# A change to a kernel

A Trainium2 kernel in raw Bass. Each change is traced through the code before it is run; then its result is given, and at the end why.

## The inputs

From the reference program:

~~~python
kernel_name = 'mk_adj_resnorm_d1_adj_r2_788ee5'
_drawn_inputs = setup_inputs
def setup_inputs(seed: int=0):
    np.random.seed(seed)
    _w = jnp.asarray
    def _rec_inputs():
        import jax
        import jax.numpy as jnp
        _gk = jax.random.key(seed)
        x = -0.0002422 + 1 * jax.random.normal(jax.random.fold_in(_gk, 1), (32, 256, 512), jnp.float32)
        _a = jax.random.bernoulli(jax.random.fold_in(_gk, 2), 0.0625, (32, 256, 256))
        adj = _a.astype(jnp.int32)
        return (x, adj)
    x, adj = _rec_inputs()
    def _L0_gnn_setup():
        import jax, jax.numpy as jnp
        import numpy as np
        IN_DIM = 512
        OUT_DIM = 512
        BATCH = 128
        NUM_OBJS = 100
        key = jax.random.key(seed)
        k1, k2, k3, k4, k5 = jax.random.split(key, 5)
        stdv = 1.0 / np.sqrt(OUT_DIM)
        feature = jax.random.normal(k1, (BATCH, NUM_OBJS, IN_DIM), dtype=jnp.float32)
        graph = jax.random.randint(k2, (BATCH, NUM_OBJS, NUM_OBJS), 0, 2, dtype=jnp.int32)
        weight = jax.random.uniform(k3, (IN_DIM, OUT_DIM), dtype=jnp.float32, minval=-stdv, maxval=stdv)
        wq = jax.random.uniform(k4, (IN_DIM, OUT_DIM), dtype=jnp.float32, minval=-stdv, maxval=stdv)
        wk = jax.random.uniform(k5, (IN_DIM, OUT_DIM), dtype=jnp.float32, minval=-stdv, maxval=stdv)
        return {'feature': feature, 'graph': graph, 'weight': weight, 'wq': wq, 'wk': wk}
    _L0_gnn_all = _L0_gnn_setup()
    _L0_gnn_in = {k: v for k, v in _L0_gnn_all.items() if k in ('weight', 'wq', 'wk')}
    del _L0_gnn_all
    return {'x': x, 'adj': adj, 'L0_gnn_weight': _L0_gnn_in['weight'], 'L0_gnn_wq': _L0_gnn_in['wq'], 'L0_gnn_wk': _L0_gnn_in['wk']}
def setup_inputs(seed=0):
    import zlib
    import numpy as np
    out = dict(_drawn_inputs(seed))
    spreads = {}
    factors = {}
    for name, (base, spread) in spreads.items():
        noise = np.random.default_rng([zlib.crc32(name.encode()), seed]).standard_normal(out[name].shape)
        drawn = base * np.exp(spread * noise) if base else spread * noise
        out[name] = jnp.asarray(drawn.astype(out[name].dtype))
    for name, factor in factors.items():
        out[name] = (out[name] * factor).astype(out[name].dtype)
    return out
~~~

## The kernel

This version passes the check below. Parts that the changes do not touch are left out, as marked.

~~~python
from contextlib import ExitStack
import concourse.bass as bass
from concourse import mybir
ALU = mybir.AluOpType
ACT = mybir.ActivationFunctionType
F32 = mybir.dt.float32
F32R = mybir.dt.float32r
I32 = mybir.dt.int32
P = 128
EPS = 1e-5
P1, P7, P6, P5, P2, P3, P4 = range(7)
HALVES = 14
DONE = {(P2, 0): 1, (P1, 0): 2, (P1, 1): 3, (P7, 0): 4, (P6, 0): 5, (P6, 1): 6, (P7, 1): 7, (P5, 0): 8,
        (P5, 1): 9, (P2, 1): 10, (P3, 0): 11, (P3, 1): 12, (P4, 0): 13, (P4, 1): 14}
COPIES = 6
SUMS = 3
A11, A12, A21, A22 = range(4)
A_ORDER = (A11, A21, A12, A22)
S1, S2, S3, S4 = range(4)
S_ORDER = (S3, S2, S1, S4)
B11, B12, B21, B22, T1, T2, T3, D4 = range(8)
W_ORDER = (T1, T3, T2, D4)
G_PLACE = {B11: 0, B21: 1, B22: 2, T1: 3, T2: 4, T3: 5, D4: 6}
def gnn_resnorm(nc: bass.Bass, x, x_t, adj_t, w, wq_t, wk_t, out):
    B, N, D = x.shape
    PAIRS = B // 2
    K = D // P
    M = N // P
    R = 2 * M
    assert D == 512 and 2 * N == 512 and PAIRS % 2 == 0 and PAIRS >= 4 and K == R
# ... lines 31 to 35 left out
    with ExitStack() as ctx:
        def sb(name, shape, dt=F32):
            return ctx.enter_context(nc.sbuf_tensor(name, shape, dt))
        def bank(name):
            return ctx.enter_context(nc.psum_tensor(name, [P, 2, N], F32))
        def sem(name):
            return ctx.enter_context(nc.semaphore(name))
# ... lines 43 to 52 left out
        xn = sb("xn", [P, 2, R, D])
# ... lines 54 to 57 left out
        v_hi = sb("v_hi", [P, R, 2, N], F32R)
        v_lo = sb("v_lo", [P, R, 2, N], F32R)
        soft = sb("soft", [P, R, N])
        p_hi = sb("p_hi", [P, R, N], F32R)
        p_lo = sb("p_lo", [P, R, N], F32R)
        squares = sb("squares", [P, D])
        g_hi = sb("g_hi", [P, 7, 2, N], F32R)
        g_lo = sb("g_lo", [P, 7, 2, N], F32R)
        w_hi = sb("w_hi", [P, 8, 2, N], F32R)
        w_lo = sb("w_lo", [P, 8, 2, N], F32R)
        neg_mean = sb("neg_mean", [P, R])
        square_sum = sb("square_sum", [P, R])
        var_eps = sb("var_eps", [P, R])
        rstd = sb("rstd", [P, R])
        minus_half = sb("minus_half", [P, R])
        c1, c2, c3, c22, c11, c21 = (parts[:, i] for i in range(6))
        w_raw, wq_raw = xn[:, 1], xn[:, 0]
        wk_raw = parts[:, 0:4].rearrange("q k j n -> q k (j n)")
        wq_hi, wq_lo = t_hi, t_lo
        wk_hi, wk_lo = a_hi[:, 1], a_lo[:, 1]
        def raw_block(raw, b):
            h, j = b // 2, b % 2
            return raw[:, 2 * h:2 * h + 2, j * N:(j + 1) * N]
        b12 = parts[:, 0]
        def quarter(x, k):
            return x[:, k // 2::2, k % 2]
        def g_sum(b):
            return xn[:, 0, b - T1].rearrange("q (j n) -> q j n", j=2)
        def w_sum(b):
            return raw_block(w_raw, {T1: B11, T2: B22, T3: B12, D4: B21}[b])
        chain = ctx.enter_context(nc.psum_tensor("chain", [P, 2, 2, N], F32))
        bank_y, bank_z = bank("bank_y"), bank("bank_z")
        chain_t, chain_v = chain[:, :, 0], chain[:, :, 1]
        ring = [chain[:, 0], chain[:, 1], bank_y[:], bank_z[:]]
        o_bank = [bank(f"o_bank{i}") for i in range(4)]
        s_bank, g_bank = o_bank[:2], o_bank
        x0_loaded = [sem(f"x0_loaded{k}") for k in range(4)]
        w_loaded = [sem(f"w_loaded{k}") for k in range(K)]
        wq_loaded = [sem(f"wq_loaded{k}") for k in range(K)]
        wk_loaded = [sem(f"wk_loaded{k}") for k in range(K)]
        xt_loaded, zeros_ready = sem("xt_loaded"), sem("zeros_ready")
        xn_loaded = [sem(f"xn_loaded{s}") for s in range(2)]
        adj_loaded = [sem(f"adj_loaded{s}") for s in range(2)]
        y_stored = [sem(f"y_stored{s}") for s in range(2)]
        w0_hi_ready, w_hi_ready, w_lo_ready = sem("w0_hi_ready"), sem("w_hi_ready"), sem("w_lo_ready")
        wt_summed, wt_hi_ready, wt_lo_ready = sem("wt_summed"), sem("wt_hi_ready"), sem("wt_lo_ready")
        qk_hi_ready, qk_lo_ready = sem("qk_hi_ready"), sem("qk_lo_ready")
        g_filled, g_hi_ready, g_lo_ready = sem("g_filled"), sem("g_hi_ready"), sem("g_lo_ready")
        b12_copied = sem("b12_copied")
        gt_summed, gt_hi_ready, gt_lo_ready = sem("gt_summed"), sem("gt_hi_ready"), sem("gt_lo_ready")
        a_hi_ready, a_lo_ready = sem("a_hi_ready"), sem("a_lo_ready")
        x_summed, s_hi_ready, s_lo_ready = sem("x_summed"), sem("s_hi_ready"), sem("s_lo_ready")
        filled, copied, summed = sem("filled"), sem("copied"), sem("summed")
        t0_filled, t_hi_ready, t_lo_ready = sem("t0_filled"), sem("t_hi_ready"), sem("t_lo_ready")
        v0_filled, v_hi_ready, v_lo_ready = sem("v0_filled"), sem("v_hi_ready"), sem("v_lo_ready")
        s_filled, o_filled = sem("s_filled"), sem("o_filled")
        masked, max_ready, exp_ready = sem("masked"), sem("max_ready"), sem("exp_ready")
        inv_ready, p_hi_ready, p_lo_ready = sem("inv_ready"), sem("p_hi_ready"), sem("p_lo_ready")
        added, mean_ready, squared = sem("added"), sem("mean_ready"), sem("squared")
        half_ready, var_ready, rstd_ready, normed = (
            sem("half_ready"), sem("var_ready"), sem("rstd_ready"), sem("normed"))
        def t_matrix(p):
            return 2 * p - 2
        def v_matrix(p):
            return 2 * p - 1
        block = ctx.enter_context(nc.Block())
        @block.sync
        def _(sp):
            def load_xt(p, second=False):
                if not second:
                    sp.wait_ge(x_summed, 4 * p - 4)
                sp.wait_ge(a_lo_ready, 4 * p)
                sp.dma_start(xt[:], x_t[p].rearrange("q (u k n) -> q u k n", u=4, k=2)).then_inc(xt_loaded, 16)
            def load_adj(p, slot):
                sp.dma_start(adj[:, slot], adj_t[p].rearrange("q (r n) -> q r n", r=R)).then_inc(adj_loaded[slot], 16)
            def load_xn(p, slot):
                sp.dma_start(xn[:, slot], x_rows[p]).then_inc(xn_loaded[slot], 16)
            def step(p, slot, stored, more=2):
                if more >= 2:
                    load_xt(p + 2)
                    sp.wait_ge(masked, 2 * p + 2)
                    load_adj(p + 2, slot)
                sp.wait_ge(normed, R * p)
                sp.dma_start(out_rows[p - 1], xn[:, 1 - slot]).then_inc(y_stored[1 - slot], 16)
                if more >= 1:
                    sp.wait_ge(y_stored[1 - slot], 16 * stored)
                    load_xn(p + 1, 1 - slot)
            x0 = x_t[0].rearrange("q (u k n) -> q u k n", u=4, k=2)
            for k in range(K):
                sp.dma_start(quarter(xt, k), quarter(x0, k)).then_inc(x0_loaded[k], 16)
                sp.dma_start(w_raw[:, k], w_rows[:, k]).then_inc(w_loaded[k], 16)
            for k in range(K):
                sp.dma_start(wq_raw[:, k], wq_rows[:, k]).then_inc(wq_loaded[k], 16)
                sp.dma_start(wk_raw[:, k], wk_rows[:, k]).then_inc(wk_loaded[k], 16)
            load_xt(1, second=True)
            load_adj(0, 0)
            load_adj(1, 1)
            sp.wait_ge(gt_lo_ready, 4)
            load_xn(0, 0)
            load_xt(2)
            sp.wait_ge(wt_lo_ready, 4)
            load_xn(1, 1)
            sp.wait_ge(masked, 2)
            load_adj(2, 0)
            step(1, 1, 1)
            step(2, 0, 1)
            with sp.Fori(1, PAIRS // 2 - 2) as i:
                step(2 * i + 1, 1, i + 1)
                step(2 * i + 2, 0, i + 1)
            step(PAIRS - 3, 1, PAIRS // 2 - 1)
            step(PAIRS - 2, 0, PAIRS // 2 - 1, more=1)
            step(PAIRS - 1, 1, PAIRS // 2, more=0)
            for r in range(R):
                sp.wait_ge(normed, R * (PAIRS - 1) + r + 1)
                sp.dma_start(out_rows[PAIRS - 1][:, r], xn[:, 1, r]).then_inc(y_stored[1], 16)
            sp.wait_ge(y_stored[0], 16 * (PAIRS // 2))
            sp.wait_ge(y_stored[1], 16 * (PAIRS // 2 - 1 + R))
        @block.tensor
        def _(pe):
            def add_chunk(dst, a, b, first, last, shared=False):
                nc.tensor.matmul(dst, a[0], b[0], start=first, stop=False, skip_group_check=shared)
                nc.tensor.matmul(dst, a[0], b[1], start=False, stop=False, skip_group_check=shared)
                return nc.tensor.matmul(dst, a[1], b[0], start=False, stop=last, skip_group_check=shared)
            LEFT = {P1: A11, P2: A12, P4: A22, P6: S2, P5: S1, P7: S3, P3: S4}
            RIGHT = {P1: B11, P2: B21, P4: D4, P6: T2, P5: T1, P7: T3, P3: B22}
            def opens(i, c):
                return i in (P1, P2) or (i, c) == (P7, 0)
            def closes(i):
                return i in (P2, P3, P4)
            def left_parts(i, slot):
                u = LEFT[i]
                if i in (P1, P2, P4):
                    return a_hi[:, slot, u], a_lo[:, slot, u]
                return s_hi[:, u], s_lo[:, u]
            def t_half(i, c, slot, to):
                xh, xl = left_parts(i, slot)
                b, cols = G_PLACE[RIGHT[i]], slice(c * P, (c + 1) * P)
                for k in range(2):
                    last = add_chunk(to[:, c], (g_hi[:, b, k, cols], g_lo[:, b, k, cols]),
                                     (xh[:, k], xl[:, k]), k == 0 and opens(i, c), k == 1 and closes(i), i != P2)
                last.then_inc(filled, 1)
            def v_half(i, c, slot, to):
                xh, xl = left_parts(i, slot)
                b, rows = RIGHT[i], slice(c * P, (c + 1) * P)
                for k in range(2):
                    last = add_chunk(to[:, c], (xh[:, k, rows], xl[:, k, rows]),
                                     (w_hi[:, b, k], w_lo[:, b, k]), k == 0 and opens(i, c), k == 1 and closes(i), i != P2)
                last.then_inc(filled, 1)
            def copy_taken(m, n):
                pe.wait_ge(copied, COPIES * m + n)
            def sum_taken(m, n):
                pe.wait_ge(summed, SUMS * m + n)
            def x_split(p, n):
                pe.wait_ge(a_lo_ready, 4 * p + n)
            def xs_split(p, n):
                pe.wait_ge(s_lo_ready, 4 * p - 4 + n)
            def fill_t(p, slot, first=False):
                m = t_matrix(p)
                if first:
                    pe.wait_ge(gt_lo_ready, 4)
                else:
                    sum_taken(m - 1, 2)
                x_split(p, 3)
                t_half(P2, 0, slot, bank_z)
                if not first:
                    pe.wait_ge(v_lo_ready, 4 * p - 2)
                t_half(P1, 0, slot, chain_t)
                t_half(P1, 1, slot, chain_t)
                if not first:
                    sum_taken(m - 1, 3)
                xs_split(p, 1)
                t_half(P7, 0, slot, bank_y)
                copy_taken(m, 1)
                xs_split(p, 2)
                t_half(P6, 0, slot, chain_t)
                copy_taken(m, 2)
                t_half(P6, 1, slot, chain_t)
                t_half(P7, 1, slot, bank_y)
                copy_taken(m, 3)
                xs_split(p, 3)
                t_half(P5, 0, slot, chain_t)
                copy_taken(m, 4)
                t_half(P5, 1, slot, chain_t)
                t_half(P2, 1, slot, bank_z)
                copy_taken(m, 5)
                xs_split(p, 4)
                t_half(P3, 0, slot, chain_t)
                copy_taken(m, 6)
                t_half(P3, 1, slot, chain_t)
                sum_taken(m, 1)
                x_split(p, 4)
                t_half(P4, 0, slot, bank_y)
                t_half(P4, 1, slot, bank_y)
# ... lines 251 to 275 left out
            def v0_parts(r, k):
                a, rows = (r // M) * 2 + k // 2, slice(r % M * P, (r % M + 1) * P)
                b, kk = k // 2 * 2, k % 2
                return ((a_hi[:, 0, a, kk, rows], a_lo[:, 0, a, kk, rows]),
                        (w_hi[:, b:b + 2, kk], w_lo[:, b:b + 2, kk]))
# ... lines 281 to 298 left out
            def fill_last_of_first_v():
                pe.wait_ge(gt_summed, 8)
                for k in range(K):
                    left, right = v0_parts(R - 1, k)
                    last = add_chunk(o_bank[3][:], left, right, k == 0, k == K - 1)
                last.then_inc(v0_filled, 1)
            def g_chunk(j, k):
                half, cols = j // 2, slice(j % 2 * P, (j % 2 + 1) * P)
                return add_chunk(g_bank[j][:], (wq_hi[:, k, half, cols], wq_lo[:, k, half, cols]),
                                 (wk_hi[:, k], wk_lo[:, k]), k == 0, k == K - 1)
            def fill_g():
                for k in range(K):
                    pe.wait_ge(qk_lo_ready, 2 * k + 2)
                    for j in range(2):
                        last = g_chunk(j, k)
                        if k == K - 1:
                            last.then_inc(g_filled, 1)
                for j in range(2, K):
                    for k in range(K):
                        last = g_chunk(j, k)
                    last.then_inc(g_filled, 1)
            def g_parts(k, j):
                kk, cols = k % 2, slice(j % 2 * P, (j % 2 + 1) * P)
                if k < 2 and j >= 2:
                    return p_hi[:, kk, cols], p_lo[:, kk, cols]
                b = G_PLACE[k // 2 * 2 + j // 2]
                return g_hi[:, b, kk, cols], g_lo[:, b, kk, cols]
            def fill_first_t():
                for k in range(K):
                    pe.wait_ge(g_lo_ready, (2, 4, 5, 6)[k])
                    h, kk = k // 2, k % 2
                    for j in range(K):
                        if k == 0 and j < R - 1:
                            pe.wait_ge(v_lo_ready, j + 1)
                        last = add_chunk(ring[j], g_parts(k, j), (a_hi[:, 0, h::2, kk], a_lo[:, 0, h::2, kk]),
                                         k == 0, k == K - 1)
                        if k == K - 1:
                            last.then_inc(t0_filled, 1)
            def fill_s(p, slot, first=False):
                for g in range(2):
                    pe.wait_ge(t_lo_ready, 4 if first else 4 * p + 3 + g)
                    if not first:
                        pe.wait_ge(added, R * p - R + g + 1)
                    for m in range(M):
                        rows = slice(m * P, (m + 1) * P)
                        for k in range(K):
                            u = 2 * g + k // 2
                            last = add_chunk(s_bank[g][:, m],
                                             (a_hi[:, slot, u, k % 2, rows], a_lo[:, slot, u, k % 2, rows]),
                                             (t_hi[:, u, k % 2], t_lo[:, u, k % 2]), k == 0, k == K - 1)
                    last.then_inc(s_filled, 1)
            def fill_o(p, first=False, last=False):
                for g in range(2):
                    pe.wait_ge(p_lo_ready, R * p + M * g + M)
                    if first:
                        pe.wait_ge(v_lo_ready, 4)
                    else:
                        pe.wait_ge(v_lo_ready, R * p + (2 if last and g == 0 else 3 + g))
                    for n in range(M):
                        rows = slice(n * P, (n + 1) * P)
                        for m in range(M):
                            t = g * M + m
                            last = add_chunk(o_bank[g * M + n][:], (p_hi[:, t, rows], p_lo[:, t, rows]),
                                             (v_hi[:, t], v_lo[:, t]), m == 0, m == M - 1)
                        last.then_inc(o_filled, 1)
            def step(p, slot, first=False):
                fill_t(p, slot, first)
                fill_o(p - 1, first)
                fill_s(p, slot)
                fill_v(p, slot, first)
            pe.wait_ge(zeros_ready, 1)
            for _ in range(7):
                nc.tensor.matmul(o_bank[1][:], s_hi[:, 0, 0, 0:P], s_hi[:, 0], start=True, stop=True)
            fill_first_v()
            fill_g()
            fill_first_t()
            fill_last_of_first_v()
            fill_s(0, 0, first=True)
            step(1, 1, first=True)
            step(2, 0)
            with pe.Fori(1, PAIRS // 2 - 1) as i:
                step(2 * i + 1, 1)
                step(2 * i + 2, 0)
            step(PAIRS - 1, 1)
            fill_o(PAIRS - 1, last=True)
        @block.scalar
        def _(act):
            def split_a(p, slot, k):
                if k == 0:
                    act.wait_ge(xt_loaded, 16 * p)
                a = A_ORDER[k]
                nc.scalar.copy(a_hi[:, slot, a], xt[:, a]).then_inc(a_hi_ready, 1)
            def split_s(p, s, first=False):
                act.wait_ge(x_summed, 4 * p - 4 + s + 1)
                if not first:
                    used_by = {S3: P7, S2: P6, S1: P5, S4: P3}[s]
                    act.wait_ge(filled, HALVES * v_matrix(p - 1) + DONE[used_by, 1])
                nc.scalar.copy(s_hi[:, s], xs[:, s]).then_inc(s_hi_ready, 1)
            def copy_part(m, i, c, src, dst, reader, first=False):
                if not first:
                    act.wait_ge(summed, SUMS * (m - 1) + reader)
                act.wait_ge(filled, HALVES * m + DONE[i, c])
                nc.scalar.copy(dst[:, c], src[:, c]).then_inc(copied, 1)
            def copy_p1(m, src, first=False):
                copy_part(m, P1, 0, src, c1, 2, first)
                copy_part(m, P1, 1, src, c1, 2, first)
            def copy_p6(m, src, first=False):
                copy_part(m, P6, 0, src, c2, 3, first)
                copy_part(m, P6, 1, src, c2, 3, first)
            def copy_p5(m, src, first=False):
                copy_part(m, P5, 0, src, c3, 1, first)
                copy_part(m, P5, 1, src, c3, 1, first)
            def split_t(p, u):
                m = t_matrix(p)
                if u == A12:
                    act.wait_ge(filled, HALVES * m + DONE[P3, 1])
                    whole = chain_t
                else:
                    act.wait_ge(summed, SUMS * m + {A22: 1, A11: 2, A21: 3}[u])
                    whole = {A22: c22, A11: c11, A21: c21}[u]
                nc.scalar.copy(t_hi[:, u], whole).then_inc(t_hi_ready, 1)
            def split_v(p, u):
                m = v_matrix(p)
                if u == A12:
                    act.wait_ge(filled, HALVES * m + DONE[P3, 1])
                    whole = chain_v
                else:
                    act.wait_ge(summed, SUMS * m + {A22: 1, A11: 2, A21: 3}[u])
                    whole = {A22: c22, A11: c11, A21: c21}[u]
                g, j = u // 2, u % 2
                nc.scalar.copy(v_hi[:, M * g:M * g + M, j], whole).then_inc(v_hi_ready, 1)
            def exponent(p, r):
                act.wait_ge(max_ready, R * p + r + 1)
                nc.scalar.activation(soft[:, r], soft[:, r], ACT.Exp, bias=neg_max[:, r:r + 1],
                                     scale=-1.0, accum_out=exp_sum[:, r:r + 1]).then_inc(exp_ready, 1)
            def split_p(p, r):
                if r == 0:
                    act.wait_ge(inv_ready, p + 1)
                nc.scalar.activation(p_hi[:, r], soft[:, r], ACT.Copy,
                                     scale=inv_sum[:, r:r + 1]).then_inc(p_hi_ready, 1)
            def centred_squares(p, slot, r, by_tile=False):
                if by_tile:
                    act.wait_ge(mean_ready, p + 1 + r)
                elif r == 0:
                    act.wait_ge(mean_ready, p + 1)
                if by_tile or r > 0:
                    act.wait_ge(squared, R * p + r)
                nc.scalar.activation(squares[:], xn[:, slot, r], ACT.Square, bias=neg_mean[:, r:r + 1],
                                     accum_out=square_sum[:, r:r + 1]).then_inc(squared, 1)
            def step(p, slot, more=True, first=False):
                m = t_matrix(p)
                copy_p1(m, chain_t, first)
                split_p(p - 1, 0)
                copy_p6(m, chain_t, first)
                split_p(p - 1, 1)
                copy_p5(m, chain_t, first)
                split_p(p - 1, 2)
                act.wait_ge(s_filled, 2 * p)
                split_t(p, A22)
                split_p(p - 1, 3)
                split_t(p, A11)
                split_t(p, A12)
                if more:
                    split_a(p + 1, 1 - slot, 0)
                split_t(p, A21)
                if more:
                    for k in range(1, 4):
                        split_a(p + 1, 1 - slot, k)
                for r in range(R):
                    centred_squares(p - 1, 1 - slot, r)
                exponent(p, 0)
                exponent(p, 1)
                m = v_matrix(p)
                copy_p1(m, chain_v)
                exponent(p, 2)
                copy_p6(m, chain_v)
                exponent(p, 3)
                copy_p5(m, chain_v)
                if more:
                    split_s(p + 1, S3)
                    split_s(p + 1, S2)
                else:
                    split_p(p, 0)
                    split_p(p, 1)
                act.wait_ge(o_filled, R * p)
                if more:
                    split_v(p, A22)
                    split_s(p + 1, S1)
                    split_v(p, A12)
                    split_v(p, A11)
                    split_s(p + 1, S4)
                    split_v(p, A21)
                else:
                    split_v(p, A12)
                    split_v(p, A11)
                    split_p(p, 2)
                    split_v(p, A22)
                    split_p(p, 3)
                    split_v(p, A21)
            def split_first_v(r):
                act.wait_ge(v0_filled, r + 1)
                nc.scalar.copy(v_hi[:, r], ring[r] if r < R - 1 else o_bank[3][:]).then_inc(v_hi_ready, 1)
            def split_g(j):
                act.wait_ge(g_filled, j + 1)
                if j < 2:
                    nc.scalar.mul(g_hi[:, G_PLACE[B11], j], g_bank[j][:, 0], -1.0).then_inc(g_hi_ready, 1)
                    nc.scalar.mul(p_hi[:, j], g_bank[j][:, 1], -1.0).then_inc(g_hi_ready, 1)
                    if j == 0:
                        act.wait_ge(qk_lo_ready, 2 * K)
                    nc.scalar.mul(b12[:, j], g_bank[j][:, 1], -1.0).then_inc(b12_copied, 1)
                else:
                    b = G_PLACE[B21]
                    nc.scalar.mul(g_hi[:, b:b + 2, j - 2], g_bank[j][:], -1.0).then_inc(g_hi_ready, 1)
            def split_gt(b):
                act.wait_ge(gt_summed, 2 * (b - T1) + 2)
                nc.scalar.copy(g_hi[:, G_PLACE[b]], g_sum(b)).then_inc(gt_hi_ready, 1)
            def split_wt(b):
                act.wait_ge(wt_summed, W_ORDER.index(b) + 1)
                nc.scalar.copy(w_hi[:, b], w_sum(b)).then_inc(wt_hi_ready, 1)
            def split_first_t(j):
                act.wait_ge(t0_filled, j + 1)
                nc.scalar.copy(t_hi[:, j // 2::2, j % 2], ring[j]).then_inc(t_hi_ready, 1)
            for k in range(K):
                act.wait_ge(x0_loaded[k], 16)
                nc.scalar.copy(quarter(a_hi[:, 0], k), quarter(xt, k)).then_inc(a_hi_ready, 1)
                if k > 0:
                    act.wait_ge(w_loaded[k], 16)
                    b = k // 2 * 2
                    nc.scalar.copy(w_hi[:, b:b + 2, k % 2],
                                   w_raw[:, k].rearrange("q (j n) -> q j n", j=2)).then_inc(w_hi_ready, 1)
            for k in range(K):
                act.wait_ge(wq_loaded[k], 16)
                act.wait_ge(wk_loaded[k], 16)
                nc.scalar.copy(wq_hi[:, k], wq_raw[:, k].rearrange("q (j n) -> q j n", j=2)).then_inc(qk_hi_ready, 1)
                nc.scalar.copy(wk_hi[:, k], wk_raw[:, k].rearrange("q (j n) -> q j n", j=2)).then_inc(qk_hi_ready, 1)
# ... lines 534 to 550 left out
            for r in range(R):
                exponent(0, r)
            act.wait_ge(gt_summed, 8)
            step(1, 1, first=True)
            step(2, 0)
            with act.Fori(1, PAIRS // 2 - 1) as i:
                step(2 * i + 1, 1)
                step(2 * i + 2, 0)
            step(PAIRS - 1, 1, more=False)
            for r in range(R):
                centred_squares(PAIRS - 1, 1, r, by_tile=True)
        @block.vector
        def _(dve):
            def rest(dst, whole, hi):
                return nc.vector.tensor_tensor(dst, whole, hi.bitcast(F32), ALU.subtract)
            def sum_c22(m):
                dve.wait_ge(copied, COPIES * m + 6)
                dve.wait_ge(filled, HALVES * m + DONE[P7, 1])
                nc.vector.tensor_tensor(c22, c3, bank_y[:], ALU.add).then_inc(summed, 1)
            def sum_c11(m):
                dve.wait_ge(copied, COPIES * m + 2)
                dve.wait_ge(filled, HALVES * m + DONE[P2, 1])
                nc.vector.tensor_tensor(c11, c1, bank_z[:], ALU.add).then_inc(summed, 1)
            def sum_c21(m):
                dve.wait_ge(copied, COPIES * m + 4)
                dve.wait_ge(filled, HALVES * m + DONE[P4, 1])
                nc.vector.tensor_tensor(c21, c2, bank_y[:], ALU.add).then_inc(summed, 1)
            T_AT, V_AT = {A22: 1, A11: 2, A12: 3, A21: 4}, {A22: 1, A12: 2, A11: 3, A21: 4}
            V_LAST = {A12: 1, A11: 2, A22: 3, A21: 4}
            def split_t(p, u):
                dve.wait_ge(t_hi_ready, 4 * p + T_AT[u])
                whole = {A22: c22, A11: c11, A12: chain_t, A21: c21}[u]
                rest(t_lo[:, u], whole, t_hi[:, u]).then_inc(t_lo_ready, 1)
            def split_v(p, u, at=V_AT):
                dve.wait_ge(v_hi_ready, 4 * p + at[u])
                whole = {A22: c22, A11: c11, A12: chain_v, A21: c21}[u]
                rows, j = slice(u // 2 * M, u // 2 * M + M), u % 2
                rest(v_lo[:, rows, j], whole, v_hi[:, rows, j]).then_inc(v_lo_ready, 1)
            def mask(p, slot, turn, g):
                if g == 0:
                    dve.wait_ge(adj_loaded[slot], 16 * turn + 16)
                dve.wait_ge(s_filled, 2 * p + g + 1)
                nc.vector.scalar_tensor_tensor(
                    out=soft[:, g * M:(g + 1) * M], in0=adj[:, slot, g * M:(g + 1) * M], scalar=0.0,
                    in1=s_bank[g][:], op0=ALU.not_equal, op1=ALU.mult).then_inc(masked, 1)
            def relu_max(p, r):
                dve.wait_ge(masked, 2 * p + r // M + 1)
                nc.vector.tensor_scalar(soft[:, r], soft[:, r], 0.0, None, ALU.min, ALU.min,
                                        accum_out=neg_max[:, r:r + 1]).then_inc(max_ready, 1)
            def invert(p):
                dve.wait_ge(exp_ready, R * p + R)
                nc.vector.reciprocal(inv_sum[:], exp_sum[:]).then_inc(inv_ready, 1)
            def split_p(p, r):
                if r == 0:
                    dve.wait_ge(inv_ready, p + 1)
                dve.wait_ge(p_hi_ready, R * p + r + 1)
                nc.vector.scalar_tensor_tensor(
                    out=p_lo[:, r], in0=soft[:, r], scalar=inv_sum[:, r:r + 1],
                    in1=p_hi[:, r].bitcast(F32), op0=ALU.mult, op1=ALU.subtract).then_inc(p_lo_ready, 1)
            def residual(p, slot, turn, r):
                if r == 0:
                    dve.wait_ge(xn_loaded[slot], 16 * turn + 16)
                dve.wait_ge(o_filled, R * p + r + 1)
                nc.vector.scalar_tensor_tensor(
                    out=xn[:, slot, r], in0=o_bank[r][:].rearrange("q j n -> q (j n)"), scalar=1.0,
                    in1=xn[:, slot, r], op0=ALU.mult, op1=ALU.add,
                    accum_out=y_sum[:, r:r + 1]).then_inc(added, 1)
            def means(p):
                dve.wait_ge(added, R * p + R)
                nc.vector.tensor_scalar_mul(neg_mean[:], y_sum[:], -1.0 / D).then_inc(mean_ready, 1)
            def variances(p):
                dve.wait_ge(squared, R * p + R)
                nc.vector.tensor_scalar(var_eps[:], square_sum[:], 1.0 / D, EPS, ALU.mult,
                                        ALU.add).then_inc(var_ready, 1)
            def normalise(p, slot, r):
                if r == 0:
                    dve.wait_ge(rstd_ready, p + 1)
                nc.vector.tensor_scalar(xn[:, slot, r], xn[:, slot, r], neg_mean[:, r:r + 1], rstd[:, r:r + 1],
                                        ALU.add, ALU.mult).then_inc(normed, 1)
            def step(p, slot, turn, more=True):
                before = turn if slot == 1 else turn - 1
                m = t_matrix(p)
                split_p(p - 1, 0)
                split_p(p - 1, 1)
                sum_c22(m)
                split_p(p - 1, 2)
                dve.wait_ge(v_lo_ready, 4 * p)
                sum_c11(m)
                split_t(p, A22)
                split_p(p - 1, 3)
                split_t(p, A11)
                split_t(p, A12)
                residual(p - 1, 1 - slot, before, 0)
                sum_c21(m)
                residual(p - 1, 1 - slot, before, 1)
                split_t(p, A21)
                residual(p - 1, 1 - slot, before, 2)
                residual(p - 1, 1 - slot, before, 3)
                means(p - 1)
                mask(p, slot, turn, 0)
                relu_max(p, 0)
                relu_max(p, 1)
                variances(p - 1)
                mask(p, slot, turn, 1)
                relu_max(p, 2)
                relu_max(p, 3)
                for r in range(R):
                    normalise(p - 1, 1 - slot, r)
                m = v_matrix(p)
                invert(p)
                sum_c22(m)
                sum_c11(m)
                if more:
                    split_v(p, A22)
                    split_v(p, A12)
                    sum_c21(m)
                    split_v(p, A11)
                    split_v(p, A21)
                else:
                    split_p(p, 0)
                    split_p(p, 1)
                    split_v(p, A12, V_LAST)
                    split_v(p, A11, V_LAST)
                    sum_c21(m)
                    split_p(p, 2)
                    split_v(p, A22, V_LAST)
                    split_p(p, 3)
                    split_v(p, A21, V_LAST)
            def split_first_v(r):
                dve.wait_ge(v_hi_ready, r + 1)
                rest(v_lo[:, r], ring[r] if r < R - 1 else o_bank[3][:], v_hi[:, r]).then_inc(v_lo_ready, 1)
            def split_g(j):
                def rest_of(dst, rows, hi):
                    nc.vector.scalar_tensor_tensor(out=dst, in0=rows, scalar=-1.0, in1=hi.bitcast(F32), op0=ALU.mult,
                                                   op1=ALU.subtract).then_inc(g_lo_ready, 1)
                dve.wait_ge(g_hi_ready, (2, 4, 5, 6)[j])
                if j < 2:
# ... lines 688 to 694 left out
            def sum_gt(b, k):
                dst = g_sum(b)[:, k]
                if b == T1:
                    dve.wait_ge(b12_copied, k + 1)
                    nc.vector.tensor_tensor(dst, g_bank[k][:, 0], b12[:, k], ALU.add).then_inc(gt_summed, 1)
                else:
                    if b != T3:
                        dve.wait_ge(gt_summed, (1 if b == T2 else 3) + k)
                    block, less = {T2: (1, g_sum(T1)), T3: (1, b12), D4: (0, g_sum(T2))}[b]
                    nc.vector.scalar_tensor_tensor(out=dst, in0=g_bank[2 + k][:, block], scalar=-1.0, in1=less[:, k],
                                                   op0=ALU.mult, op1=ALU.subtract).then_inc(gt_summed, 1)
            def split_gt(b):
                dve.wait_ge(gt_hi_ready, b - T1 + 1)
                rest(g_lo[:, G_PLACE[b]], g_sum(b), g_hi[:, G_PLACE[b]]).then_inc(gt_lo_ready, 1)
            def split_first_t(j):
                dve.wait_ge(t_hi_ready, j + 1)
                rest(t_lo[:, j // 2::2, j % 2], ring[j], t_hi[:, j // 2::2, j % 2]).then_inc(t_lo_ready, 1)
            nc.vector.memset(s_hi[:, 0].bitcast(F32), 0.0).then_inc(zeros_ready, 1)
            dve.wait_ge(w_loaded[0], 16)
            nc.vector.tensor_copy(w_hi[:, 0:2, 0], w_raw[:, 0].rearrange("q (j n) -> q j n", j=2)).then_inc(w0_hi_ready, 1)
# ... lines 715 to 758 left out
            def mean_of(r):
                dve.wait_ge(added, R * (PAIRS - 1) + r + 1)
                nc.vector.tensor_scalar_mul(neg_mean[:, r:r + 1], y_sum[:, r:r + 1],
                                            -1.0 / D).then_inc(mean_ready, 1)
            def variance_of(r):
                dve.wait_ge(squared, R * (PAIRS - 1) + r + 1)
                nc.vector.tensor_scalar(var_eps[:, r:r + 1], square_sum[:, r:r + 1], 1.0 / D, EPS, ALU.mult,
                                        ALU.add).then_inc(var_ready, 1)
            def normalise_last(r):
                dve.wait_ge(rstd_ready, PAIRS + r)
                nc.vector.tensor_scalar(xn[:, 1, r], xn[:, 1, r], neg_mean[:, r:r + 1], rstd[:, r:r + 1],
                                        ALU.add, ALU.mult).then_inc(normed, 1)
            for r in range(R):
                residual(PAIRS - 1, 1, PAIRS // 2 - 1, r)
                mean_of(r)
                if r >= 1:
                    variance_of(r - 1)
                if r >= 2:
                    normalise_last(r - 2)
            variance_of(R - 1)
            normalise_last(R - 2)
            normalise_last(R - 1)
        @block.gpsimd
        def _(pool):
            def sum_x(p, first=False):
                pool.wait_ge(xt_loaded, 16 * p)
                if not first:
                    pool.wait_ge(s_lo_ready, 4 * p - 4)
                nc.gpsimd.tensor_tensor(xs[:, S1], xt[:, A21], xt[:, A22], ALU.add).then_inc(x_summed, 1)
                pool.wait_ge(x_summed, 4 * p - 3)
                nc.gpsimd.tensor_tensor(xs[:, S2], xs[:, S1], xt[:, A11], ALU.subtract).then_inc(x_summed, 1)
                nc.gpsimd.tensor_tensor(xs[:, S3], xt[:, A11], xt[:, A21], ALU.subtract).then_inc(x_summed, 1)
                pool.wait_ge(x_summed, 4 * p - 2)
                nc.gpsimd.tensor_tensor(xs[:, S4], xt[:, A12], xs[:, S2], ALU.subtract).then_inc(x_summed, 1)
            def split_a(p, slot):
                for k, a in enumerate(A_ORDER):
                    pool.wait_ge(a_hi_ready, 4 * p + k + 1)
                    nc.gpsimd.tensor_tensor(a_lo[:, slot, a], xt[:, a], a_hi[:, slot, a].bitcast(F32),
                                            ALU.subtract).then_inc(a_lo_ready, 1)
            def split_s(p):
                for k, s in enumerate(S_ORDER):
                    pool.wait_ge(s_hi_ready, 4 * p - 4 + k + 1)
                    nc.gpsimd.tensor_tensor(s_lo[:, s], xs[:, s], s_hi[:, s].bitcast(F32),
                                            ALU.subtract).then_inc(s_lo_ready, 1)
            def reciprocal_root(p):
                pool.wait_ge(var_ready, p + 1)
                nc.gpsimd.tensor_tensor(rstd[:], var_eps[:], minus_half[:], ALU.pow).then_inc(rstd_ready, 1)
            def step(p, slot):
                sum_x(p + 1)
                split_a(p + 1, 1 - slot)
                reciprocal_root(p - 1)
                split_s(p + 1)
            nc.gpsimd.memset(minus_half[:], -0.5).then_inc(half_ready, 1)
            pool.wait_ge(half_ready, 1)
            pool.wait_ge(qk_lo_ready, 2 * K)
            sum_x(1, first=True)
            split_a(1, 1)
            split_s(1)
            nc.gpsimd.tensor_tensor(w_sum(T1), raw_block(w_raw, B12), raw_block(w_raw, B11),
                                    ALU.subtract).then_inc(wt_summed, 1)
            pool.wait_ge(wt_summed, 1)
            nc.gpsimd.tensor_tensor(w_sum(T3), raw_block(w_raw, B22), raw_block(w_raw, B12),
                                    ALU.subtract).then_inc(wt_summed, 1)
            nc.gpsimd.tensor_tensor(w_sum(T2), raw_block(w_raw, B22), w_sum(T1), ALU.subtract).then_inc(wt_summed, 1)
            pool.wait_ge(wt_summed, 3)
            nc.gpsimd.tensor_tensor(w_sum(D4), raw_block(w_raw, B21), w_sum(T2), ALU.subtract).then_inc(wt_summed, 1)
            for k, b in enumerate(W_ORDER):
                pool.wait_ge(wt_hi_ready, k + 1)
                nc.gpsimd.tensor_tensor(w_lo[:, b], w_sum(b), w_hi[:, b].bitcast(F32),
                                        ALU.subtract).then_inc(wt_lo_ready, 1)
            step(1, 1)
            step(2, 0)
            with pool.Fori(1, PAIRS // 2 - 1) as i:
                step(2 * i + 1, 1)
                step(2 * i + 2, 0)
            reciprocal_root(PAIRS - 2)
            for r in range(R):
                pool.wait_ge(var_ready, PAIRS + r)
                nc.gpsimd.tensor_tensor(rstd[:, r:r + 1], var_eps[:, r:r + 1], minus_half[:, r:r + 1],
                                        ALU.pow).then_inc(rstd_ready, 1)
def kernel(x, adj, L0_gnn_weight, L0_gnn_wq, L0_gnn_wk):
    import numpy as np
    from concourse import bacc
    from concourse.bass_utils import run_bass_kernel_spmd
    x, adj = np.asarray(x), np.asarray(adj)
    B, N, D = x.shape
    arrays = {
        "x": np.ascontiguousarray(x),
        "x_t": np.ascontiguousarray(
            x.reshape(B // 2, 2, N, 2, 2, P).transpose(0, 5, 1, 3, 4, 2)).reshape(B // 2, P, -1),
        "adj_t": np.ascontiguousarray(
            adj.reshape(B // 2, 2, N, N // P, P).transpose(0, 4, 1, 3, 2)).reshape(B // 2, P, -1),
        "w": np.ascontiguousarray(L0_gnn_weight),
        "wq_t": np.ascontiguousarray(np.asarray(L0_gnn_wq).T),
        "wk_t": np.ascontiguousarray(np.asarray(L0_gnn_wk).T),
    }
    nc = bacc.Bacc("TRN2", target_bir_lowering=False, num_devices=1)
    args = [nc.dram_tensor(f"in_{name}", a.shape, mybir.dt.from_np(a.dtype), kind="ExternalInput").ap()
            for name, a in arrays.items()]
    out = nc.dram_tensor("out", x.shape, F32, kind="ExternalOutput").ap()
    gnn_resnorm(nc, *args, out)
    r = run_bass_kernel_spmd(nc, [{f"in_{name}": a for name, a in arrays.items()}], core_ids=[0])
    return r.results[0]["out"]
~~~

## The check

Each version is built for the chip and then run in the instruction-level simulator with its race detector on. The run must end, and the outputs must be finite and agree with the reference within bounds. A version can fail by a data race, a semaphore race, a deadlock, NaN or inf, wrong values, a read of memory that it has not written, or a refusal by the build. The simulator fills memory that was never written with NaN and refuses most reads of bytes that still belong to an earlier tile. The race detector takes semaphore waits and drains, with what follows from them, as order. Queue order serves between TensorE's matmuls and transposes, except in the row-tile case below; on another engine it does not order a compute instruction's write after an earlier compute instruction's read, whatever the distance. It also counts as data races, when nothing orders them, two engines on one PSUM bank and 32-partition quadrant, reads included; two matmuls from different row tiles of one tiling mode into one bank and quadrant; and two Pool instructions in which different Q7 cores both read or both write the same 16 partitions, the cores being counted from each operand's start partition. A wait on an engine's compute instruction covers its earlier compute instructions. Most reads of SBUF or PSUM bytes last written under another tensor's name are refused, padding included.

## Change 1, to the kernel above

~~~diff
--- before.py
+++ after.py
@@ -18,6 +18,7 @@
 A_ORDER = (A11, A21, A12, A22)
 S1, S2, S3, S4 = range(4)
 S_ORDER = (S3, S2, S1, S4)
+V_LAST = {A22: 1, A11: 2, A12: 3, A21: 4}
 B11, B12, B21, B22, T1, T2, T3, D4 = range(8)
 W_ORDER = (T1, T3, T2, D4)
 G_PLACE = {B11: 0, B21: 1, B22: 2, T1: 3, T2: 4, T3: 5, D4: 6}
@@ -70,6 +71,8 @@
         var_eps = sb("var_eps", [P, R])
         rstd = sb("rstd", [P, R])
         minus_half = sb("minus_half", [P, R])
+        half_stats = sb("half_stats", [P, 2, 6])
+        row_stats = sb("row_stats", [P, 2])
         c1, c2, c3, c22, c11, c21 = (parts[:, i] for i in range(6))
         w_raw, wq_raw = xn[:, 1], xn[:, 0]
         wk_raw = parts[:, 0:4].rearrange("q k j n -> q k (j n)")
@@ -91,6 +94,7 @@
         ring = [chain[:, 0], chain[:, 1], bank_y[:], bank_z[:]]
         o_bank = [bank(f"o_bank{i}") for i in range(4)]
         s_bank, g_bank = o_bank[:2], o_bank
+        last_row_half = bank_z[:, 1]
         x0_loaded = [sem(f"x0_loaded{k}") for k in range(4)]
         w_loaded = [sem(f"w_loaded{k}") for k in range(K)]
         wq_loaded = [sem(f"wq_loaded{k}") for k in range(K)]
@@ -110,9 +114,11 @@
         filled, copied, summed = sem("filled"), sem("copied"), sem("summed")
         t0_filled, t_hi_ready, t_lo_ready = sem("t0_filled"), sem("t_hi_ready"), sem("t_lo_ready")
         v0_filled, v_hi_ready, v_lo_ready = sem("v0_filled"), sem("v_hi_ready"), sem("v_lo_ready")
-        s_filled, o_filled = sem("s_filled"), sem("o_filled")
+        s_filled, o_filled, half_filled = sem("s_filled"), sem("o_filled"), sem("half_filled")
         masked, max_ready, exp_ready = sem("masked"), sem("max_ready"), sem("exp_ready")
         inv_ready, p_hi_ready, p_lo_ready = sem("inv_ready"), sem("p_hi_ready"), sem("p_lo_ready")
+        half_added, half_measured, row_aggregated = sem("half_added"), sem("half_measured"), sem("row_aggregated")
+        last_var_ready, centred, scaled = sem("last_var_ready"), sem("centred"), sem("scaled")
         added, mean_ready, squared = sem("added"), sem("mean_ready"), sem("squared")
         half_ready, var_ready, rstd_ready, normed = (
             sem("half_ready"), sem("var_ready"), sem("rstd_ready"), sem("normed"))
@@ -167,8 +173,11 @@
             step(PAIRS - 3, 1, PAIRS // 2 - 1)
             step(PAIRS - 2, 0, PAIRS // 2 - 1, more=1)
             step(PAIRS - 1, 1, PAIRS // 2, more=0)
-            for r in range(R):
-                sp.wait_ge(normed, R * (PAIRS - 1) + r + 1)
+            for r in (0, 1, R - 1, R - 2):
+                if r == R - 2:
+                    sp.wait_ge(scaled, 1)
+                else:
+                    sp.wait_ge(normed, R * (PAIRS - 1) + min(r, 2) + 1)
                 sp.dma_start(out_rows[PAIRS - 1][:, r], xn[:, 1, r]).then_inc(y_stored[1], 16)
             sp.wait_ge(y_stored[0], 16 * (PAIRS // 2))
             sp.wait_ge(y_stored[1], 16 * (PAIRS // 2 - 1 + R))
@@ -347,13 +356,13 @@
                                              (a_hi[:, slot, u, k % 2, rows], a_lo[:, slot, u, k % 2, rows]),
                                              (t_hi[:, u, k % 2], t_lo[:, u, k % 2]), k == 0, k == K - 1)
                     last.then_inc(s_filled, 1)
-            def fill_o(p, first=False, last=False):
+            def fill_o(p, first=False):
                 for g in range(2):
                     pe.wait_ge(p_lo_ready, R * p + M * g + M)
                     if first:
                         pe.wait_ge(v_lo_ready, 4)
                     else:
-                        pe.wait_ge(v_lo_ready, R * p + (2 if last and g == 0 else 3 + g))
+                        pe.wait_ge(v_lo_ready, R * p + 3 + g)
                     for n in range(M):
                         rows = slice(n * P, (n + 1) * P)
                         for m in range(M):
@@ -361,6 +370,23 @@
                             last = add_chunk(o_bank[g * M + n][:], (p_hi[:, t, rows], p_lo[:, t, rows]),
                                              (v_hi[:, t], v_lo[:, t]), m == 0, m == M - 1)
                         last.then_inc(o_filled, 1)
+            def fill_last_o():
+                p = PAIRS - 1
+                for u in (A11, A22, A12, A21):
+                    g, j = u // 2, u % 2
+                    pe.wait_ge(p_lo_ready, R * p + M * g + M)
+                    pe.wait_ge(v_lo_ready, R * p + V_LAST[u])
+                    for n in range(M):
+                        rows = slice(n * P, (n + 1) * P)
+                        for m in range(M):
+                            t = g * M + m
+                            last = add_chunk(last_row_half if (u, n) == (A22, M - 1) else o_bank[g * M + n][:, j],
+                                             (p_hi[:, t, rows], p_lo[:, t, rows]),
+                                             (v_hi[:, t, j], v_lo[:, t, j]), m == 0, m == M - 1, True)
+                        if u in (A12, A21):
+                            last.then_inc(o_filled, 1)
+                        elif (u, n) == (A22, M - 1):
+                            last.then_inc(half_filled, 1)
             def step(p, slot, first=False):
                 fill_t(p, slot, first)
                 fill_o(p - 1, first)
@@ -380,7 +406,7 @@
                 step(2 * i + 1, 1)
                 step(2 * i + 2, 0)
             step(PAIRS - 1, 1)
-            fill_o(PAIRS - 1, last=True)
+            fill_last_o()
         @block.scalar
         def _(act):
             def split_a(p, slot, k):
@@ -480,6 +506,8 @@
                 else:
                     split_p(p, 0)
                     split_p(p, 1)
+                    split_p(p, 2)
+                    split_p(p, 3)
                 act.wait_ge(o_filled, R * p)
                 if more:
                     split_v(p, A22)
@@ -489,11 +517,9 @@
                     split_s(p + 1, S4)
                     split_v(p, A21)
                 else:
+                    split_v(p, A22)
+                    split_v(p, A11)
                     split_v(p, A12)
-                    split_v(p, A11)
-                    split_p(p, 2)
-                    split_v(p, A22)
-                    split_p(p, 3)
                     split_v(p, A21)
             def split_first_v(r):
                 act.wait_ge(v0_filled, r + 1)
@@ -557,8 +583,14 @@
                 step(2 * i + 1, 1)
                 step(2 * i + 2, 0)
             step(PAIRS - 1, 1, more=False)
-            for r in range(R):
+            for r in range(R - 1):
                 centred_squares(PAIRS - 1, 1, r, by_tile=True)
+            r = R - 2
+            act.wait_ge(squared, R * PAIRS - 1)
+            nc.scalar.activation(squares[:], xn[:, 1, r], ACT.Identity, bias=neg_mean[:, r:r + 1]).then_inc(centred, 1)
+            act.wait_ge(rstd_ready, PAIRS + R - 2)
+            act.wait_ge(centred, 1)
+            nc.scalar.activation(xn[:, 1, r], squares[:], ACT.Copy, scale=rstd[:, r:r + 1]).then_inc(scaled, 1)
         @block.vector
         def _(dve):
             def rest(dst, whole, hi):
@@ -576,7 +608,6 @@
                 dve.wait_ge(filled, HALVES * m + DONE[P4, 1])
                 nc.vector.tensor_tensor(c21, c2, bank_y[:], ALU.add).then_inc(summed, 1)
             T_AT, V_AT = {A22: 1, A11: 2, A12: 3, A21: 4}, {A22: 1, A12: 2, A11: 3, A21: 4}
-            V_LAST = {A12: 1, A11: 2, A22: 3, A21: 4}
             def split_t(p, u):
                 dve.wait_ge(t_hi_ready, 4 * p + T_AT[u])
                 whole = {A22: c22, A11: c11, A12: chain_t, A21: c21}[u]
@@ -667,14 +698,12 @@
                     split_v(p, A11)
                     split_v(p, A21)
                 else:
-                    split_p(p, 0)
-                    split_p(p, 1)
+                    for r in range(R):
+                        split_p(p, r)
+                    split_v(p, A22, V_LAST)
+                    split_v(p, A11, V_LAST)
                     split_v(p, A12, V_LAST)
-                    split_v(p, A11, V_LAST)
                     sum_c21(m)
-                    split_p(p, 2)
-                    split_v(p, A22, V_LAST)
-                    split_p(p, 3)
                     split_v(p, A21, V_LAST)
             def split_first_v(r):
                 dve.wait_ge(v_hi_ready, r + 1)
@@ -768,16 +797,34 @@
                 dve.wait_ge(rstd_ready, PAIRS + r)
                 nc.vector.tensor_scalar(xn[:, 1, r], xn[:, 1, r], neg_mean[:, r:r + 1], rstd[:, r:r + 1],
                                         ALU.add, ALU.mult).then_inc(normed, 1)
-            for r in range(R):
-                residual(PAIRS - 1, 1, PAIRS // 2 - 1, r)
+            def last_half(j, first):
+                row, cols = xn[:, 1, R - 1], slice(j * N, (j + 1) * N)
+                if first:
+                    dve.wait_ge(half_filled, 1)
+                else:
+                    dve.wait_ge(o_filled, R * PAIRS)
+                nc.vector.tensor_tensor(row[:, cols], last_row_half if j else o_bank[R - 1][:, 0], row[:, cols], ALU.add).then_inc(half_added, 1)
+                dve.wait_ge(half_added, 1 if first else 2)
+                nc.vector.bn_stats(half_stats[:, j], row[:, cols]).then_inc(half_measured, 1)
+            last = PAIRS - 1
+            dve.wait_ge(xn_loaded[1], 16 * (PAIRS // 2))
+            last_half(1, True)
+            for r in range(R - 1):
+                residual(last, 1, PAIRS // 2 - 1, r)
                 mean_of(r)
                 if r >= 1:
                     variance_of(r - 1)
-                if r >= 2:
-                    normalise_last(r - 2)
-            variance_of(R - 1)
-            normalise_last(R - 2)
-            normalise_last(R - 1)
+            last_half(0, False)
+            dve.wait_ge(half_measured, 2)
+            nc.vector.bn_aggr(row_stats[:], half_stats[:]).then_inc(row_aggregated, 1)
+            dve.wait_ge(row_aggregated, 1)
+            nc.vector.tensor_scalar(var_eps[:, R - 1:R], row_stats[:, 1:2], EPS, None, ALU.add).then_inc(last_var_ready, 1)
+            variance_of(R - 2)
+            for r in range(R - 2):
+                normalise_last(r)
+            dve.wait_ge(rstd_ready, PAIRS + R - 2)
+            nc.vector.tensor_scalar(xn[:, 1, R - 1], xn[:, 1, R - 1], row_stats[:, 0:1], rstd[:, R - 1:R],
+                                    ALU.subtract, ALU.mult).then_inc(normed, 1)
         @block.gpsimd
         def _(pool):
             def sum_x(p, first=False):
@@ -832,10 +879,14 @@
                 step(2 * i + 1, 1)
                 step(2 * i + 2, 0)
             reciprocal_root(PAIRS - 2)
-            for r in range(R):
+            for r in range(R - 2):
                 pool.wait_ge(var_ready, PAIRS + r)
                 nc.gpsimd.tensor_tensor(rstd[:, r:r + 1], var_eps[:, r:r + 1], minus_half[:, r:r + 1],
                                         ALU.pow).then_inc(rstd_ready, 1)
+            pool.wait_ge(last_var_ready, 1)
+            pool.wait_ge(var_ready, PAIRS + R - 2)
+            nc.gpsimd.tensor_tensor(rstd[:, R - 2:R], var_eps[:, R - 2:R], minus_half[:, R - 2:R],
+                                    ALU.pow).then_inc(rstd_ready, 1)
 def kernel(x, adj, L0_gnn_weight, L0_gnn_wq, L0_gnn_wk):
     import numpy as np
     from concourse import bacc
~~~

### Trace

1. The hunks in order.
   - Module: `V_LAST` becomes a global with a new order (A22, A11, A12, A21).
   - Buffers: `half_stats` [P,2,6] and `row_stats` [P,2] in SBUF; `last_row_half = bank_z[:, 1]`.
   - Semaphores: `half_filled`, `half_added`, `half_measured`, `row_aggregated`, `last_var_ready`, `centred`, `scaled`.
   - SP: the last four stores go in row order 0, 1, 3, 2, row 2 on `scaled`.
   - PE: `fill_o` loses its `last` branch; `fill_last_o` fills by half banks.
   - ACT: last step's `split_p` 2 and 3 move ahead of the `o_filled` wait, `split_v` is reordered; the tail has three squares, then Identity and Copy on row 2.
   - DVE: last step reordered; tail uses `last_half`, `bn_stats`, `bn_aggr`.
   - Pool: two single-column roots, then one over columns 2:4.

2. Space. Visible tensors: xn 16384, v 16384, soft 4096, p 8192, squares 2048, g 28672, w 32768, five small ones 80. Fourteen declaration lines are left out (43-52, 54-57). Sizes implied by use: parts 12288, xt and xs 16384, a 32768, s 16384, t 16384, adj 8192, four small ones 64. The sum is 211088 bytes; the addition is 48 + 8, giving 211144. The Trainium skill puts the usable space at about 208 KiB, 212992 bytes. About 1.8 KB remains, enough even if each small tensor is padded to 32 bytes. The implied sizes are an inference, but the growth is 56 bytes.

3. Numbers: B=32, PAIRS=16, R=K=4, M=2, last pair p=15, t matrix 28, v matrix 29.

4. ACT last step: does `split_p(15, 2)` overwrite `p_hi[:, 2]` while PE still reads it in `fill_o(14)`? The `o_filled` wait, 60, now comes later. However, PE's order is `fill_t`, `fill_o(p - 1)`, `fill_s`, `fill_v`. Before `split_p`, ACT runs `copy_p1(m, chain_v)` with `act.wait_ge(filled, HALVES * m + DONE[i, c])`, m=29, an increment made in `fill_v(15)`. That wait covers PE's earlier matmuls, `fill_o(14)` included. The DVE writes of `p_lo` follow `p_hi_ready`, hence the same wait. Ordered.

5. `split_v` order. ACT emits A22 (`summed` 88), A11 (89), A12 (`filled` of P3), A21 (90). DVE waits `v_hi_ready` 61, 62, 63, 64 by `V_LAST`, the same order. `v_hi` is written after `o_filled` 60, and `v_lo` after that through `v_hi_ready`.

6. Can this cycle? DVE: invert (needs all exponents, ahead of `copy_p5` on ACT), sum_c22 (needs `copied` 180 from `copy_p5`, ahead of ACT's `split_p`), sum_c11, four `split_p`, then A22, A11, A12, sum_c21, A21. ACT's `split_p` needs `inv_ready` 16, already issued by DVE. PE's P4 needs `sum_taken(m, 1)`, supplied before DVE blocks on `split_p`. `fill_v` is left out, but its printed analogue needs no sum after that. sum_c21 waits only for `copied` and P4. No cycle appears.

7. `fill_o` elsewhere keeps 3+g: under `V_AT`, count 3 includes A12 and A11, count 4 A21. It equals the old non-last value.

8. `fill_last_o` by hand.
   - A11: g=0, j=0; waits `p_lo_ready` 62, `v_lo_ready` 62; writes `o_bank[0][:,0]`, `o_bank[1][:,0]`.
   - A22: g=1, j=1; waits 64 and 61; writes `o_bank[2][:,1]`, then `bank_z[:,1]`, with `half_filled` 1.
   - A12: `v_lo_ready` 63; `o_bank[0][:,1]`, `o_bank[1][:,1]`; `o_filled` 61, 62.
   - A21: 64; `o_bank[2][:,0]`, `o_bank[3][:,0]`; `o_filled` 63, 64.
   Every operand used, t = 2g+m and half j, is split by then.

9. Does `start` on A12 destroy the A11 half? By the Trainium skill's PSUM page, a first matmul clears written-bits over the whole bank, not data. Each group is finished before the next opens in that bank, so the old half stays intact and is never accumulated into again. The groups use disjoint columns and run in sequence. No partial sum is lost.

10. Reuse of banks. `bank_z` was last read by DVE in `sum_c11(29)`, ahead of `split_v(A22)` on DVE; PE waits `v_lo_ready` 62 first, which covers it. `o_bank[0..1]` were read by mask(15), `o_bank[2..3]` by residual(14), both earlier on DVE than the `p_lo` increments PE waits on.

11. Collisions while reading. `last_half(1, True)` reads `bank_z` after `half_filled`; PE never returns there. `residual(15, 0)` waits 61, when bank 0 is complete; PE is then in bank 1. Row 1 waits 62, row 2 waits 63, and `o_bank[2]` is then whole. `last_half(0, False)` waits 64, then reads only `o_bank[3][:,0]`, so the unwritten other half is never used. One PSUM input per instruction, which is allowed.

12. DVE statistics chain. `xn_loaded[1]` 128 precedes the first half. Each `tensor_tensor` increments `half_added`, waited as 1 then 2 before its `bn_stats`. `half_measured` 2 precedes `bn_aggr`, `row_aggregated` 1 precedes both readers of `row_stats`. Six values per half, two halves of 256, give mean and population variance, matching the `1.0 / D` form. The Trainium skill does not detail these two instructions' operands; shapes [P,6] and [P,2,6] to [P,2] are consistent with one another.

13. `var_eps[:, 3:4]` was last read by `reciprocal_root(14)`; DVE's `normalise(14)` waited `rstd_ready` 15, so that read is finished. `variance_of` 0, 1, 2 give `var_ready` 16, 17, 18. Pool waits 16, 17, then `last_var_ready` 1 and 18, covering both columns. `rstd_ready` ends 16, 17, 18. The columns of `rstd` were last read by normalise(14), ahead of var_ready 16 on DVE.

14. `neg_mean` column r: DVE's earlier reads in normalise(14) precede `residual(15, r)`, whose `added` is waited before `mean_of`. That is a real wait, so the write-after-read is ordered; ACT's reads were covered by `squared` 60.

15. ACT tail: `mean_ready` 16, 17, 18 for three squares; `squared` reaches 63 = R*PAIRS-1, the waited value. Identity then rewrites `squares` after that wait, `centred` 1 guards its read, and `rstd_ready` 18 supplies `rstd[:, 2]`. Copy writes `xn[:, 1, 2]` after Identity's read completed. An AP bias and an AP scale are both what ACTIVATE takes.

16. Final normalise of row 3: in place after `half_measured` 2, with `rstd_ready` 18. Value is (x - mean) * rstd; the other rows add a negated mean, so signs agree. `normed` is 60 + 2 + 1 = 63.

17. SP: rows 0, 1, 3 wait 61, 62, 63 by `min(r, 2) + 1`; row 2 waits `scaled` 1. Four stores keep the final total 16*(7+4). DVE waits `squared` 63 in `variance_of(2)`, and ACT reaches it without needing `rstd`, so the tail cannot lock.

18. Weighing: no fault is found. The riskiest new access is PE's write of `bank_z[:, 1]`, closed by `pe.wait_ge(v_lo_ready, R * p + V_LAST[u])` standing after `sum_c11`. Residual doubt lies in builder acceptance of the statistics calls and the omitted `op1`. The forecast is a pass.

Verdict before the run: it passes the check (chance of passing: 88 in 100).

### Result

The version passed the check. It also gave the right result on a Trainium2 chip.

## Why change 1 passed

A near version failed with a data race:

~~~text
RaceCondition: Single-core race (core 0)
READ(var_eps) without proper synchronization with prior op WRITE(var_eps) which is DVE instruction #595, but this READ is only synchronized with DVE instructions through #594.
Prior Instruction I-3404 : DVE TensorScalarPtr wait:S[squared]>=63 out=[dt.float32@var_eps_set+2:[[4, 128], [1, 1]]] in=[dt.float32@square_sum_set+2:[[4, 128], [1, 1]], 0.001953125, 0.00001] op0=AluOpType.mult reverse0=False op1=AluOpType.add reverse1=False apply_transpose=False is_tensor_scalar_addr=False is_scalar_tensor_tensor=False is_tensor_tensor_scan=False negate_second_output=False  update:S[var_ready]++1
[cut]
~~~

From that version to this one (the hunks that bear on the fault; 3 others are left out):

~~~diff
--- before.py
+++ after.py
@@ -118,5 +118,6 @@
         masked, max_ready, exp_ready = sem("masked"), sem("max_ready"), sem("exp_ready")
         inv_ready, p_hi_ready, p_lo_ready = sem("inv_ready"), sem("p_hi_ready"), sem("p_lo_ready")
-        half_added, half_added_stats, row_aggregated = sem("half_added"), sem("half_added_stats"), sem("row_aggregated")
+        half_added, half_measured, row_aggregated = sem("half_added"), sem("half_measured"), sem("row_aggregated")
+        last_var_ready, centred, scaled = sem("last_var_ready"), sem("centred"), sem("scaled")
         added, mean_ready, squared = sem("added"), sem("mean_ready"), sem("squared")
         half_ready, var_ready, rstd_ready, normed = (
@@ -806,12 +816,12 @@
                     variance_of(r - 1)
             last_half(0, False)
-            dve.wait_ge(half_added_stats, 2)
+            dve.wait_ge(half_measured, 2)
             nc.vector.bn_aggr(row_stats[:], half_stats[:]).then_inc(row_aggregated, 1)
             dve.wait_ge(row_aggregated, 1)
-            nc.vector.tensor_scalar(var_eps[:, R - 1:R], row_stats[:, 1:2], EPS, None, ALU.add).then_inc(var_ready, 1)
+            nc.vector.tensor_scalar(var_eps[:, R - 1:R], row_stats[:, 1:2], EPS, None, ALU.add).then_inc(last_var_ready, 1)
             variance_of(R - 2)
-            for r in range(R - 1):
+            for r in range(R - 2):
                 normalise_last(r)
-            dve.wait_ge(rstd_ready, PAIRS + R - 1)
+            dve.wait_ge(rstd_ready, PAIRS + R - 2)
             nc.vector.tensor_scalar(xn[:, 1, R - 1], xn[:, 1, R - 1], row_stats[:, 0:1], rstd[:, R - 1:R],
                                     ALU.subtract, ALU.mult).then_inc(normed, 1)
@@ -870,8 +880,12 @@
                 step(2 * i + 2, 0)
             reciprocal_root(PAIRS - 2)
-            for r in range(R):
+            for r in range(R - 2):
                 pool.wait_ge(var_ready, PAIRS + r)
                 nc.gpsimd.tensor_tensor(rstd[:, r:r + 1], var_eps[:, r:r + 1], minus_half[:, r:r + 1],
                                         ALU.pow).then_inc(rstd_ready, 1)
+            pool.wait_ge(last_var_ready, 1)
+            pool.wait_ge(var_ready, PAIRS + R - 2)
+            nc.gpsimd.tensor_tensor(rstd[:, R - 2:R], var_eps[:, R - 2:R], minus_half[:, R - 2:R],
+                                    ALU.pow).then_inc(rstd_ready, 1)
 def kernel(x, adj, L0_gnn_weight, L0_gnn_wq, L0_gnn_wk):
     import numpy as np
~~~

The easiest place to break was the hand-over of `var_eps` from DVE to Pool. DVE now writes column 3 before `variance_of(R - 2)` writes column 2.

In the near version both writes incremented `var_ready`. Fifteen `variances` calls and `variance_of(0)`, `variance_of(1)` bring it to 17, so column 3's write made it 18 and column 2's made it 19. Pool's trip r=2 waited `var_ready, PAIRS + r` = 18, which column 3's write already meets, and then read column 2.

The message fits. The unordered write is DVE #595, offset `var_eps_set+2`, waiting `squared` >= 63, which is `variance_of(2)`; the read is covered only through #594. It does not name the reader; likely it is Pool's `ALU.pow` on column 2.

Here column 3's write increments `last_var_ready`, so `var_ready` 18 can come only from `variance_of(2)`. `pool.wait_ge(var_ready, PAIRS + R - 2)` together with `pool.wait_ge(last_var_ready, 1)` covers both columns before the joint read of `R - 2:R`.

The deciding rule, from the message and the check: a wait orders a read only after the instructions its count covers. The version passed the check and gave the right result on a chip; the near version on a chip is not run.

The trace in hindsight. Step 13 decided it: it counts `var_ready` 16, 17, 18, has Pool wait for `last_var_ready` 1 and 18, and closes both columns. It did not remark that one shared count would have broken the hand-over, and step 18 named `bank_z[:, 1]` as riskiest instead.

Step 2 inferred the sizes of left-out tensors, steps 4 and 6 leaned on the left-out `fill_v`, and step 12 assumed what `bn_stats` and `bn_aggr` compute. The result settles the space, the statistics calls and the omitted `op1`.

To carry over. When a change reorders producers that share one counting semaphore, recount which write supplies each waited value, and check that it is the write of the column the reader then takes, or a later compute instruction of the same engine.
